# A change to a kernel

A Trainium2 kernel in raw Bass. Each change is traced through the code before it is run; then its result is given, and at the end why.

## The inputs

From the reference program:

~~~python
kernel_name = 'mk_lm_tower_d2_tok_ids512_r4_52d6c5'
~~~

The reference program's inputs, by name, type and shape:

~~~text
x: int32 [4, 1024]
mask_BS_i1_0: int32 [4, 1024]
L0_tok_tok_emb: float32 [8000, 128]
L0_tok_pos_emb: float32 [1024, 128]
L0_tok_Wq: float32 [2, 128, 128]
L0_tok_Wk: float32 [2, 128, 128]
L0_tok_Wv: float32 [2, 128, 128]
L0_tok_Wo: float32 [2, 128, 128]
L0_tok_bo: float32 [2, 128]
L0_tok_ln1_g: float32 [2, 128]
L0_tok_ln1_b: float32 [2, 128]
L0_tok_ln2_g: float32 [2, 128]
L0_tok_ln2_b: float32 [2, 128]
L0_tok_W1: float32 [2, 128, 512]
L0_tok_b1: float32 [2, 512]
L0_tok_W2: float32 [2, 512, 128]
L0_tok_b2: float32 [2, 128]
L0_attn_gamma: float32 [128]
L0_attn_beta: float32 [128]
L0_attn_w_xyz: float32 [128, 384]
L0_attn_b_xyz: float32 [384]
L0_attn_w_end: float32 [128, 128]
L0_attn_b_end: float32 [128]
L0_ffn_Wr: float32 [8, 128]
L0_ffn_W1: float32 [8, 512, 128]
L0_ffn_W2: float32 [8, 128, 512]
L1_attn_Wq: float32 [128, 128]
L1_attn_Wk: float32 [128, 64]
L1_attn_Wv: float32 [128, 64]
L1_ffn_gate_w: float32 [128, 16]
L1_ffn_gate_b: float32 [16]
L1_ffn_shared_w1: float32 [128, 192]
L1_ffn_shared_b1: float32 [192]
L1_ffn_shared_w2: float32 [96, 128]
L1_ffn_shared_b2: float32 [128]
L1_ffn_shared_act: float32 [5]
L1_ffn_expert_w1: float32 [16, 128, 192]
L1_ffn_expert_b1: float32 [16, 192]
L1_ffn_expert_w2: float32 [16, 96, 128]
L1_ffn_expert_b2: float32 [16, 128]
L1_ffn_expert_act: float32 [16, 5]
~~~

## The kernel

This version passes the check below. Parts that the changes do not touch are left out, as marked.

~~~python
from contextlib import ExitStack
import numpy as np
import concourse.bass as bass
from concourse import mybir
F32 = mybir.dt.float32
BF16 = mybir.dt.bfloat16
F32R = mybir.dt.float32r
I32 = mybir.dt.int32
ALU = mybir.AluOpType
ACT = mybir.ActivationFunctionType
AX_X = mybir.AxisListType.X
P = 128
B, T = 4, 1024
N = B * T
CH = 512
NCH = N // CH
# ... lines 17 to 52 left out
    before = dict(calls=0, mx=0, red=0, sc=0, items=0, qk=0, chain=0, init=0, oev=0, stores=0, z=0, rest_v=0, rest_p=0, rest_n=0)
# ... lines 54 to 59 left out
        g["links"] = sum(g["splits"])
        g["stores"] = 13
        g["rest"] = {"window": "nnn", "full": REST_FULL, "causal": REST_CAUSAL}[mode]
        g["z_parts"] = (0, 3) if mode == "window" else (0, 1, 2, 3)
        g["ahead"] = 1 if mode == "window" else 3
        g["evacs"] = 3 if mode == "window" else 1
        g["slots"] = 2 * SLOTS if mode == "window" else SLOTS
        g["late"], g["turn"] = mode == "full", {"window": 1, "full": 0, "causal": 6}[mode]
        g["fills"] = 5 if mode == "window" else 4
        before["calls"] += calls
        before["init"] += calls * g["fills"]
        before["stores"] += calls * (B // 2) * g["stores"]
        before["oev"] += calls * U * g["evacs"]
        before["z"] += calls * (U // 2) * len(g["z_parts"])
        for who in "vpn":
            before["rest_" + who] += calls * U * g["rest"].count(who)
        before["mx"] += calls * U * len(max_steps(g))
        before["red"] += calls * U * (len(max_steps(g)) + 1)
        before["sc"] += calls * U * g["steps"]
        before["items"] += calls * B * (n_qk + g["nt"] // 4)
        before["qk"] += calls * B * n_qk
        before["chain"] += calls * B * g["links"]
        out[mode] = g
    return out
def max_steps(g):
    if g["mode"] == "window":
        return [(4 * s, 0, CH) for s in range(3)]
    out = []
    for t in range(g["nt"]):
        end = (t + 1) * P if g["mode"] == "causal" else T
        out += [(t, k0, min(CH, end - k0)) for k0 in range(0, end, CH)]
    return out
def at(n, step=1):
    return (n + CREDIT) * step
def build(nc, A):
    with ExitStack() as ctx:
        def sb(name, shape, dt=F32):
            return ctx.enter_context(nc.sbuf_tensor(name, shape, dt))
        credited = []
        def sem(name):
            return ctx.enter_context(nc.semaphore(name))
        def sems(prefix, names, dma=()):
            made = {}
            for n in list(names) + list(dma):
                made[n] = sem(f"{prefix}_{n}")
                credited.append((made[n], 16 if n in dma else 1))
            return made
        def scratch(name, shape, dt=F32):
            return nc.dram_tensor(name, shape, dt, kind="Internal").ap()
        q_stack = scratch("q_stack", (U, STACK, 1152), BF16)
        k_stack = scratch("k_stack", (U, STACK + 3, 1184), BF16)
        v_scr = scratch("v_scr", (B, H, P, 12 * HD))
        z_scr = [scratch(f"z_scr{x}", (U, HD, T)) for x in range(4)]
        g0_scr = scratch("g0_scr", (N // P, E0, P))
        g1_scr = scratch("g1_scr", (N // P, E1, P))
        xT = sb("xT", [P, N])
        hT = sb("hT", [P, N])
        ident = sb("ident", [P, P])
        identb = sb("identb", [P, P], BF16)
        mean_w = sb("mean_w", [P, P])
        band_q = sb("band_q", [P, 4, P], BF16)
        band_k = sb("band_k", [P, 4, P - 2 * WIN], BF16)
        causal_q = sb("causal_q", [P, P], BF16)
        causal_k = sb("causal_k", [P, P], BF16)
        mask_f = sb("mask_f", [P, B, 1184], BF16)
        eps_t = sb("eps_t", [P, 1])
        one_t = sb("one_t", [P, 1])
        ones_row = sb("ones_row", [1, P])
        w_tok = sb("w_tok", [P, 4, P])
        w_tok1 = sb("w_tok1", [P, FF])
        w_tok2 = sb("w_tok2", [P, FB, P])
        vec_tok = sb("vec_tok", [P, 6])
        b1_tok = sb("b1_tok", [P, FB])
        w_a0 = sb("w_a0", [P, 4, P])
        vec_a0 = sb("vec_a0", [P, 5])
        bv_a0 = sb("bv_a0", [1, P])
        w_a1 = sb("w_a1", [P, 5, P])
        wr0 = sb("wr0", [P, E0])
        wr1 = sb("wr1", [P, E1])
        br1 = sb("br1", [E1, 1])
# ... lines 140 to 146 stand in the diff
            def take(shape, dt=F32, parts=P):
                n = int(np.prod(shape))
                words = n if dt in (F32, I32) else (n + 1) // 2
                v = work[0:parts, used[0]:used[0] + words]
                used[0] += words
                assert used[0] <= WORK, used[0]
                if dt != F32:
                    v = v.bitcast(dt)
                if len(shape) == 2:
                    v = v.rearrange("p (a b) -> p a b", a=shape[0])
                if len(shape) == 3:
                    v = v.rearrange("p (a b c) -> p a b c", a=shape[0], b=shape[1])
                return v
            return take
        bank = ctx.enter_context(nc.psum_tensor("bank", [P, 8, CH], F32))
        s_const = sem("const_ready")
        s_w = sem("weights_in")
        s_wl = sem("layer_weights_in")
        s_credit = sem("credit_given")
        s_pool = sem("masks_built")
        s_phase = sem("phase_end")
        s_settled = sem("settled")
        GEO = geometries()
        layer_phases = ("ln1", "qkv", "attn", "out", "ln2", "ffn")
        late_phases = ("ln3", "res", "ln4", "qkv0", "attn0", "out0", "ln5", "gate0", "moe",
                       "ln6", "qkv1", "attn1", "out1", "ln7", "gate1", "swi")
        def settled(eng):
            eng.sem_inc(s_settled, 1)
        def phase_end(eng, name, l=0):
            if name == "em":
                k = 1
            elif name in layer_phases:
                k = l * len(layer_phases) + (2 + layer_phases.index(name))
            else:
                k = 2 + LAYERS * len(layer_phases) + late_phases.index(name)
            settled(eng)
            eng.drain().then_inc(s_phase, 1)
            eng.wait_ge(s_phase, 5 * k)
            settled(eng)
        EM = sems("em", ["idx_f", "idx_T", "idx", "posed", "turned", "copied", "cur", "mask_rows"],
                  ["tok", "pos", "mask", "mask_out"])
        gathered = [sem(f"gathered{x}") for x in range(4)]
        TB = T // P
        take = area()
        em_tok = take([P], I32, 32)
        em_f = take([P], F32, 32)
        em_neg = take([P], F32, 32)
        em_idx = take([N // P], I32)
        em_cur = [take([TB], I32) for _ in range(2)]
        em_row = [take([P]) for _ in range(4)]
        em_sum = [take([P]) for _ in range(4)]
        em_pos = take([TB, P])
        em_mi = take([B, T], I32)
        em_mr = [take([3, 1184], BF16) for _ in range(B)]
        def em_batches(eng, body):
            with eng.Fori(0, B // 2) as i:
                for p in range(2):
                    body(2 * i + p, p)
        def em_sp(sp):
            sp.dma_start(em_tok, A["x"].rearrange("b (t p) -> (b t) p", p=P)).then_inc(EM["tok"], 16)
            sp.dma_start(em_pos, A["pos"].rearrange("(t p) d -> p t d", p=P)).then_inc(EM["pos"], 16)
            sp.dma_start(em_mi, A["mask"].partition_broadcast(P)).then_inc(EM["mask"], 16)
        def em_sp_mask(sp):
            for b in range(B):
                sp.wait_ge(EM["mask_rows"], at(3 * (b + 1) + 1))
                for h in range(H):
                    sp.dma_start(k_stack[b * H + h:b * H + h + 1, STACK:STACK + 3, :], em_mr[b][0:1, :, :]
                                 ).then_inc(EM["mask_out"], 16)
            sp.wait_ge(EM["mask_out"], at(B * H, 16))
        def em_pool(pool):
            pool.wait_ge(EM["idx"], at(1))
            def body(b, p):
                settled(pool)
                pool.tensor_copy(em_cur[p], em_idx[:, bass.ds(b * TB, TB)]).then_inc(EM["cur"], 1)
                pool.wait_ge(EM["cur"], at(b + 1))
                settled(pool)
                for t in range(TB):
                    g, n = t % 4, b * TB + t
                    pool.wait_ge(EM["posed"], at(n + 1 - 4))
                    settled(pool)
                    pool.indirect_dma_start(out=em_row[g], out_offset=None, in_=A["tok"],
                                            in_offset=bass.IndirectOffsetOnAxis(ap=em_cur[p][:, t:t + 1], axis=0),
# ... lines 229 to 269 left out
        def em_act(act):
            def body(b, p):
                for t in range(TB):
                    g, n = t % 4, b * TB + t
                    act.wait_ge(EM["turned"], at(n + 1))
                    act.activation(xT[:, bass.ds(n * P, P)], bank[:, g, 0:P], ACT.Copy).then_inc(EM["copied"], 1)
# ... lines 276 to 282 left out
        LN_NAMES = ["mean", "cent", "sq", "var", "log", "rstd", "vr", "vrr", "newton", "raw", "norm", "done"]
# ... lines 284 to 295 left out
        def ln_pool(pool, S, base):
            for c in range(NCH):
# ... lines 298 to 301 left out
                settled(pool)
                pool.tensor_scalar(t, t, -0.5, 1.5, ALU.mult, ALU.add).then_inc(S["newton"], 1)
        def ln_dve(v, S, base, src, gained=False):
            def norm(c):
                v.wait_ge(S["newton"], at(base + c + 1))
                v.wait_ge(S["raw"], at(base + c + 1))
                out = ln_n[:, c, :] if gained else hT[:, c * CH:(c + 1) * CH]
# ... lines 309 to 313 left out
            for c in range(NCH):
# ... lines 315 to 317 left out
                v.tensor_tensor(ln_n[:, c, :], ln_c[:, c, :], ln_r[:, c, :], ALU.mult).then_inc(S["raw"], 1)
# ... lines 319 to 321 left out
        def ln_act(act, S, base, gain, weights=None):
            def apply(c):
                act.wait_ge(S["norm"], at(base + c + 1))
                act.activation(hT[:, c * CH:(c + 1) * CH], ln_n[:, c, :], ACT.Identity,
                               bias=gain[1], scale=gain[0]).then_inc(S["done"], 1)
            settled(act)
# ... lines 328 to 333 left out
            for c in range(NCH):
# ... lines 335 to 339 left out
                if c == 3 and weights is not None:
                    act.wait_ge(s_wl, weights)
                    settled(act)
# ... lines 343 to 378 left out
        def qkv_pool(pool, S, l, g):
            R = QB[g["mode"]]
            def prepare(i, p):
# ... lines 382 to 384 left out
                settled(pool)
                main = pool.tensor_scalar(R["h"][:, p, g["pad"]:g["pad"] + T], hT[:, bass.ds(b * T, T)], 1.0,
# ... lines 387 to 391 left out
                pool.tensor_copy(R["h"][:, p, 0:g["pad"]],
                                 hT[:, bass.ds(b * T, 1)].broadcast_to([P, g["pad"]])).then_inc(S["h"], 1)
                pool.tensor_copy(R["h"][:, p, g["pad"] + T:g["nk"]],
                                 hT[:, bass.ds(b * T + T - 1, 1)].broadcast_to([P, g["nk"] - g["pad"] - T])
# ... lines 396 to 407 left out
        def qkv_pe(pe, S, l, g, wq, wk, wv, wq2=None, wk2=None, bv=None):
            R = QB[g["mode"]]
            items = qkv_items(g)
            def body(i, p, more):
                b = 2 * i + p
                for n, (kind, c, w) in enumerate(items):
# ... lines 414 to 426 left out
                    else:
                        x = hT[:, bass.ds(b * T + c, w)]
# ... lines 429 to 437 left out
        def qkv_act(act, S, l, g, bq=0.0, bk=0.0):
# ... lines 439 to 460 left out
        def qkv_dve(v, S, l, g):
# ... lines 462 to 469 left out
            def body(i, p, more):
# ... lines 471 to 478 left out
                for n, (kind, c, w) in enumerate(items[:n_qk(g)]):
# ... lines 480 to 490 left out
                    if g["mode"] == "window" and kind == "k":
                        link(v.tensor_tensor(f, f, mask_f[:, bass.ds(b, 1), c0:c0 + w].rearrange("p a t -> p (a t)"),
# ... lines 493 to 497 left out
        def qkv_sp(sp, S, l, g):
# ... lines 499 to 503 left out
            if g["mode"] == "window":
                sp.wait_ge(S["pads"], at(6 * (l + 1)))
                settled(sp)
            def body(i, p, more):
# ... lines 508 to 510 left out
                for j, part in enumerate(Q_PARTS):
                    sp.dma_start(q_stack[bass.ds(b * H, H), j * HD:(j + 1) * HD, 0:g["nq"]],
                                 R["qp"][p][:, part, 0:g["nq"]]).then_inc(stored, 16)
                sp.wait_ge(S["q"], at(g["before"]["qk"] + (n + 1) * n_qk(g)))
                for j, part in enumerate(K_PARTS):
                    sp.dma_start(k_stack[bass.ds(b * H, H), j * HD:(j + 1) * HD, 0:g["nk"]],
                                 R["kp"][p][:, part, 0:g["nk"]]).then_inc(stored, 16)
                sp.wait_ge(S["evac"], at(g["before"]["items"] + (n + 1) * len(items)))
                sp.dma_start(v_scr[bass.ds(b, 1), :, :, 0:g["nt"] * HD].rearrange("b h p x -> p (b h) x"),
# ... lines 520 to 548 left out
        AT_NAMES = ["init", "vpad", "vchain", "mx", "red", "neg", "mt", "split", "sc", "exp", "rest_v", "rest_p",
# ... lines 550 to 586 left out
        def attn_sp(sp, S, l, g):
            R = AB[g["mode"]]
            def load(i, j, start=False):
# ... lines 590 to 595 left out
                sp.dma_start(R["q"][0:STACK, j, :],
                             q_stack[bass.ds(u, 1), :, 0:g["nq"]].rearrange("u r t -> (u r) t")).then_inc(s, 16)
                sp.dma_start(R["k"][0:rows, j, :],
                             k_stack[bass.ds(u, 1), 0:rows, 0:g["nk"]].rearrange("u r t -> (u r) t")).then_inc(s, 16)
                sp.dma_start(R["vc"][:, j, :, :].rearrange("p t d -> p (t d)"),
                             v_flat[bass.ds(u, 1), :, 0:g["nt"] * HD].rearrange("u p x -> (u p) x")).then_inc(s, 16)
            def row(i, j):
                s = slot_sem(S, "row", j)
                sp.wait_ge(S["split"], at(first(g, l) + g["slots"] * i + j + 1))
# ... lines 605 to 607 left out
            def store(i, j):
                u, s = g["slots"] * i + j, slot_sem(S, "z", j)
                sp.wait_ge(S["oev"], at(g["before"]["oev"] + (l * U + u + 1) * g["evacs"]))
                for x in g["z_parts"]:
                    z = R["z"][x * HD:(x + 1) * HD, j % 2, 0:T]
                    if g["mode"] == "causal":
                        sp.dma_start(scrambled(z_scr[x])[bass.ds(u, 1), :, :, :].rearrange("u s h r -> (u h) s r"),
                                     z.rearrange("p (s r) -> p s r", s=8)).then_inc(s, 16)
                    else:
                        sp.dma_start(z_scr[x][bass.ds(u, 1), :, :].rearrange("u d t -> (u d) t"), z).then_inc(s, 16)
# ... lines 618 to 639 left out
        def attn_pool(pool, S, l, g):
# ... lines 641 to 647 left out
            for x, (tile, value) in enumerate(fills):
                pool.memset(tile, value).then_inc(S["init"], 1)
                pool.wait_ge(S["init"], at(g["before"]["init"] + l * g["fills"] + x + 1))
                settled(pool)
            def values(i, j, fresh=False):
                u = first(g, l) + g["slots"] * i + j
                pool.wait_ge(slot_sem(S, "load", j), loads_in(g, l, i, j))
                settled(pool)
                v = R["vc"][:, j, :, :]
                if g["mode"] == "window":
                    if not fresh:
                        pool.wait_ge(S["pv"], at(step_no(g, l, i, j, 0) - 3 * g["steps"]))
                        settled(pool)
# ... lines 661 to 663 left out
                def link(x, ins):
                    ins.then_inc(S["vchain"], 1)
                    pool.wait_ge(S["vchain"], at(links + x))
                    settled(pool)
# ... lines 668 to 674 left out
            def split(i, j):
# ... lines 676 to 678 left out
                settled(pool)
                rest = R["a"][0:g["nt"], j % 4, 0:g["qt"]]
                part = [R["ap"][0:g["nt"], j % 4, x, 0:g["qt"]] for x in range(3)]
                def link(x, ins):
                    ins.then_inc(S["chain"], 1)
                    pool.wait_ge(S["chain"], at(links + x))
                    settled(pool)
# ... lines 686 to 688 left out
                pool.tensor_tensor(part[2], rest, part[1], ALU.subtract).then_inc(S["split"], 1)
            def body(i, j, ahead, more):
                for t in range(g["steps"]):
                    if g["rest"][t] == "p":
                        make_rest(pool, S, l, g, i, j, t)
                    if more and t == 1 and g["late"]:
                        split(i + (j + 1) // g["slots"], (j + 1) % g["slots"])
# ... lines 696 to 699 left out
            if g["late"]:
                split(0, 0)
# ... lines 702 to 821 left out
        def attn_act(act, S, l, g):
            R = AB[g["mode"]]
            ring = 3 if g["mode"] == "window" else 4
            settled(act)
# ... lines 826 to 863 left out
        def attn_dve(v, S, l, g):
# ... lines 865 to 886 left out
            def split(i, j):
# ... lines 888 to 904 left out
                v.sem_inc(S["split"], 1)
# ... lines 906 to 908 left out
            def body(i, j, ahead, more):
                i2, j2 = i + (j + 2) // g["slots"], (j + 2) % g["slots"]
                for t in range(g["steps"]):
                    now = max_slice(g, t) if ahead else []
                    if more and t == 0 and g["late"]:
                        split(i + (j + 1) // g["slots"], (j + 1) % g["slots"])
# ... lines 915 to 920 left out
                    if ahead and t == g["turn"] and not g["late"]:
                        split(i2, j2)
            for j in range(2):
                for s in range(len(MS)):
                    maximum(0, j, s)
                if j == 0 or not g["late"]:
                    split(0, j)
# ... lines 928 to 939 left out
        OU_NAMES = ["n1", "n2", "log", "rec", "dr", "newton", "raw", "z", "mm", "x"]
# ... lines 941 to 945 left out
        def out_sp(sp, S, l, scramble=False, parts=True):
# ... lines 947 to 960 left out
        def out_act(act, S, l, parts=True):
            settled(act)
# ... lines 963 to 971 left out
        def out_pool(pool, S, l, parts=True):
            for c in range(NCH):
# ... lines 974 to 982 left out
                settled(pool)
                pool.tensor_scalar(ou_t[:, g, :], ou_t[:, g, :], -1.0, 2.0, ALU.mult, ALU.add
                                   ).then_inc(S["newton"], 1)
        def out_dve(v, S, l, bias, project=True, parts=True):
            def raw(c):
# ... lines 988 to 995 left out
                v.tensor_tensor(ou_z[:, g, :], ou_n[:, g, :], ou_r[:, g, :], ALU.mult).then_inc(S["raw"], 1)
            def z(c):
                n, g = l * NCH + c, c % OR
                v.wait_ge(S["raw"], at(n + 1))
# ... lines 1000 to 1011 left out
            for c in range(NCH + 3):
                if c >= 3:
                    add(c - 3)
                if c < NCH:
                    raw(c)
# ... lines 1017 to 1028 left out
        def ffn_pe(pe, S, l):
            def up(c, g):
                for k in range(FB):
                    pe.wait_ge(S["act"], at((l * NCH + c) * FB + k + 1 - 4))
                    pe.matmul(bank[:, k, :], w_tok1[:, k * P:(k + 1) * P], hT[:, bass.ds(c * CH, CH)],
# ... lines 1034 to 1059 left out
        def ffn_dve(v, S, l):
            with v.Fori(0, NCH // 2) as i:
                for g in range(2):
                    v.wait_ge(S["down"], at(l * NCH + 2 * i + g + 1))
                    x = xT[:, bass.ds((2 * i + g) * CH, CH)]
# ... lines 1065 to 1067 left out
        take = area()
        ga_l = take([2, CH])
        ga_buf = [take([NT_ * E1]) for _ in range(6)]
        ga_m = [take([NT_]) for _ in range(4)]
        ga_out = take([4, P])
        GA_NAMES = ["mm", "lg", "turn", "tok", "chain", "shift", "exp", "gates", "rows", "copied"]
        GA_DMA = ["out"]
        def gate_views(E):
            return [x[:, 0:NT_ * E].rearrange("p (t e) -> p t e", e=E) for x in ga_buf]
        def gate_pe(pe, S, E, wr):
            with pe.Fori(0, NCH // 2) as i:
                for g in range(2):
                    n = 2 * i + g
                    pe.wait_ge(S["lg"], at(n + 1 - 2))
                    pe.matmul(bank[0:E, g, :], wr, hT[:, bass.ds(n * CH, CH)], start=True, stop=True
                              ).then_inc(S["mm"], 1)
                    pe.wait_ge(S["lg"], at(n + 1))
                    pe.wait_ge(S["tok"], at(n + 1 - 2))
                    settled(pe)
                    for t in range(4):
                        last = pe.transpose(bank[:, 2 + g, t * E:(t + 1) * E], ga_l[0:E, g, t * P:(t + 1) * P],
                                            ident[0:E, 0:E])
                    last.then_inc(S["turn"], 1)
            pe.wait_ge(S["gates"], at(1))
            for x in range(NT_ * E // P):
                last = pe.transpose(bank[:, 4, x * P:(x + 1) * P], ga_buf[5][:, x * P:(x + 1) * P], ident[:, :])
            last.then_inc(S["rows"], 1)
        def gate_act(act, S, E, bias):
            with act.Fori(0, NCH // 2) as i:
                for g in range(2):
                    n = 2 * i + g
                    act.wait_ge(S["mm"], at(n + 1))
                    act.wait_ge(S["turn"], at(n + 1 - 2))
                    act.activation(ga_l[0:E, g, :], bank[0:E, g, :], ACT.Identity, bias=bias).then_inc(S["lg"], 1)
            key = gate_views(E)[1]
            act.wait_ge(S["shift"], at(1))
            act.activation(key, key, ACT.Exp).then_inc(S["exp"], 1)
        def gate_dve(v, S, E):
            lt, key, order, first, second, w = gate_views(E)
            count = [0]
            def link(ins):
                ins.then_inc(S["chain"], 1)
                count[0] += 1
                v.wait_ge(S["chain"], at(count[0]))
            def wide(x):
                return x.unsqueeze(2).broadcast_to([P, NT_, E])
            def pick(one, source, top):
                link(v.tensor_reduce(top, source, AX_X, ALU.max))
                link(v.tensor_tensor(key, source, wide(top), ALU.is_equal))
                link(v.tensor_tensor(key, key, order, ALU.mult))
                link(v.tensor_reduce(ga_m[2], key, AX_X, ALU.max))
                link(v.tensor_tensor(one, order, wide(ga_m[2]), ALU.is_equal))
            for e in range(E):
                link(v.memset(order[:, :, e:e + 1], float(E - e)))
            with v.Fori(0, NCH // 2) as i:
                for g in range(2):
                    n = 2 * i + g
                    v.wait_ge(S["turn"], at(n + 1))
                    v.tensor_copy(ga_buf[0][:, bass.ds(n * 4 * E, 4 * E)], bank[:, 2 + g, 0:4 * E]
                                  ).then_inc(S["tok"], 1)
            v.wait_ge(S["tok"], at(NCH))
            pick(first, lt, ga_m[0])
            link(v.tensor_scalar(w, first, -1.0, 1.0, ALU.mult, ALU.add))
            link(v.tensor_tensor(w, w, lt, ALU.mult))
            link(v.scalar_tensor_tensor(out=w, in0=first, scalar=-BIG, in1=w, op0=ALU.mult, op1=ALU.add))
            pick(second, w, ga_m[1])
            link(v.tensor_tensor(w, first, second, ALU.add))
            link(v.tensor_tensor(key, lt, wide(ga_m[0]), ALU.subtract))
            v.sem_inc(S["shift"], 1)
            v.wait_ge(S["exp"], at(1))
            link(v.tensor_tensor(key, key, w, ALU.mult))
            link(v.tensor_reduce(ga_m[2], key, AX_X, ALU.add))
            link(v.reciprocal(ga_m[3], ga_m[2]))
            v.tensor_tensor(w, key, wide(ga_m[3]), ALU.mult).then_inc(S["gates"], 1)
            v.wait_ge(S["rows"], at(1))
            n = NT_ * E // P
            v.tensor_copy(ga_out[:, 0:n, :], bank[:, 4, 0:n * P].rearrange("p (a b) -> p a b", a=n)
                          ).then_inc(S["copied"], 1)
        def gate_sp(sp, S, E, scr):
            sp.wait_ge(S["copied"], at(1))
# ... lines 1148 to 1154 stand in the diff
        W_PIECES = 4
        def split_sizes(which):
            return (E0 * FF, 2 * (E1 + 1) * I1)[which]
        def w_part(which, x):
            n = split_sizes(which)
            return r_work[:, x * n:(x + 1) * n]
        def h_part(p, x):
            return r_work[:, 8192 + (2 * p + x) * CH:8192 + (2 * p + x + 1) * CH]
        def weights_split(pool, which):
            n = split_sizes(which) // W_PIECES
            high, low = w_part(which, 0), w_part(which, 1)
            pool.wait_ge(SPLIT["raw"], at(1 if which == 0 else 3, 16))
            for x in range(W_PIECES):
                c = slice(x * n, (x + 1) * n)
                pool.tensor_scalar(high[:, c], raw_w[:, c], 1.0, None, ALU.mult).then_inc(SPLIT["w_high"], 1)
            for x in range(W_PIECES):
                c = slice(x * n, (x + 1) * n)
                pool.wait_ge(SPLIT["w_high"], at(which * W_PIECES + x + 1))
# ... lines 1173 to 1179 stand in the diff
        def split_product(pe, out, high, low, p):
            pe.matmul(out, high, h_part(p, 0), start=True, stop=False)
            pe.matmul(out, high, h_part(p, 1), start=False, stop=False)
            return pe.matmul(out, low, h_part(p, 0), start=False, stop=True)
        def chunk_pairs(eng, body):
            with eng.Fori(0, NCH // 2 - 1) as i:
                for p in range(2):
                    body(i, p, 2)
            for p in range(2):
                body(NCH // 2 - 1, p, 1 - p)
        take = area()
        mo_r = take([2, FB, CH])
        mo_g = take([4, CH])
        mo_t = take([2, CH])
        MO_NAMES = ["up", "act", "down", "t", "x"]
        MO_DMA = ["g0", "g1", "g2", "g3"]
        def moe_sp(sp, S):
            with sp.Fori(0, NCH) as c:
                for e in range(E0):
                    sp.wait_ge(S["t"], at(c * E0 + e + 1 - 4))
                    sp.dma_start(mo_g[:, e % 4, :].rearrange("p (t q) -> p t q", t=4),
                                 g0_scr[bass.ds(c * 4, 4), e, :].partition_broadcast(P)
                                 ).then_inc([S["g0"], S["g1"], S["g2"], S["g3"]][e % 4], 16)
        def moe_pool(pool):
            def body(i, p, left):
                if left == 2:
                    pool.wait_ge(MO["up"], at((2 * i + p + 1) * E0 * FB))
                    settled(pool)
                    input_split(pool, 0, i + 1, p)
            input_split(pool, 0, 0, 0)
            input_split(pool, 0, 0, 1)
            chunk_pairs(pool, body)
        def moe_pe(pe, S):
            def up(i, p, e):
                c = 2 * i + p
                if e == 0:
                    pe.wait_ge(SPLIT["h_low"], at(c + 1))
                for k in range(FB):
                    pe.wait_ge(S["act"], at((c * E0 + e) * FB + k + 1 - 4))
                    w = slice(e * FF + k * P, e * FF + (k + 1) * P)
                    split_product(pe, bank[:, k, :], w_part(0, 0)[:, w], w_part(0, 1)[:, w], p).then_inc(S["up"], 1)
            def down(c, e):
                n = c * E0 + e
                pe.wait_ge(S["t"], at(n + 1 - 2))
                for k in range(FB):
                    pe.wait_ge(S["act"], at(n * FB + k + 1))
                    last = pe.matmul(bank[:, 4 + e % 2, :], w_e2[:, e, k, :], mo_r[:, e % 2, k, :],
                                     start=(k == 0), stop=(k == FB - 1))
                last.then_inc(S["down"], 1)
            def body(i, p, left):
                for e in range(E0):
                    if e < E0 - 1:
                        up(i, p, e + 1)
                    elif left:
                        up(i + p, 1 - p, 0)
                    down(2 * i + p, e)
            up(0, 0, 0)
            chunk_pairs(pe, body)
        def moe_act(act, S):
            settled(act)
            act.preload_act_table(ACT.Gelu)
            with act.Fori(0, NCH) as c:
                for e in range(E0):
                    n = c * E0 + e
                    act.wait_ge(S["down"], at(n + 1 - 2))
                    for k in range(FB):
                        act.wait_ge(S["up"], at(n * FB + k + 1))
                        act.activation(mo_r[:, e % 2, k, :], bank[:, k, :], ACT.Gelu).then_inc(S["act"], 1)
        def moe_dve(v, S):
            with v.Fori(0, NCH) as c:
                for e in range(E0):
                    n = c * E0 + e
                    v.wait_ge(S["down"], at(n + 1))
                    v.wait_ge([S["g0"], S["g1"], S["g2"], S["g3"]][e % 4], at(c * 2 + e // 4 + 1, 16))
                    v.wait_ge(S["x"], at(n + 1 - 2))
                    v.tensor_tensor(mo_t[:, e % 2, :], bank[:, 4 + e % 2, :], mo_g[:, e % 4, :],
                                    ALU.mult).then_inc(S["t"], 1)
                    v.wait_ge(S["t"], at(n + 1))
                    x = xT[:, bass.ds(c * CH, CH)]
                    v.tensor_tensor(x, x, mo_t[:, e % 2, :], ALU.add).then_inc(S["x"], 1)
# ... lines 1260 to 1303 left out
        def swi_sp(sp, S):
# ... lines 1305 to 1308 left out
            with sp.Fori(0, NCH) as c:
                sp.wait_ge(S["down"], at(c * KB))
                sp.dma_start(sw_cw[0:E1, :].rearrange("e (t q) -> e t q", t=4),
                             g1_scr[bass.ds(c * 4, 4), :, :].rearrange("t e q -> e t q")).then_inc(S["cw"], 16)
                for k in range(GB):
                    sp.wait_ge(S["u"], at(c * GB + k + 1 - 4))
                    for r, n, e in segments(k):
                        sp.dma_start(sw_g[r:r + n, k % 4, :].rearrange("p (t q) -> p t q", t=4),
                                     g1_scr[bass.ds(c * 4, 4), e, :].partition_broadcast(n)
                                     ).then_inc([S["g0"], S["g1"], S["g2"], S["g3"]][k % 4], 16)
        def swi_pool(pool, S):
            pool.memset(sw_cw[0:E2, :], 1.0).then_inc(S["ones"], 1)
            def body(i, p, left):
# ... lines 1322 to 1328 left out
                if left == 2:
                    pool.wait_ge(S["hu"], at((c + 1) * KB))
                    settled(pool)
# ... lines 1332 to 1335 left out
        def swi_pe(pe, S):
            def hidden(i, p, k):
                m, c = rows(k), 2 * i + p
                if k == 0:
                    pe.wait_ge(SPLIT["h_low"], at(NCH + c + 1))
# ... lines 1341 to 1395 left out
        def swi_dve(v, S):
            raw = sw_p[:, 5:7, :]
            v.wait_ge(S["w"], at(3, 16))
            v.scalar_tensor_tensor(out=sw_c, in0=raw, scalar=-1.0, in1=raw, op0=ALU.mult,
                                   op1=ALU.max).then_inc(S["prep"], 1)
            v.wait_ge(S["prep"], at(3))
            v.scalar_tensor_tensor(out=sw_c, in0=raw, scalar=0.0, in1=sw_c, op0=ALU.max,
# ... lines 1403 to 1431 left out
            def chunk(c, more):
# ... lines 1433 to 1439 left out
                x = xT[:, bass.ds(c * CH, CH)]
# ... lines 1441 to 1449 left out
        FI = sems("fi", ["staged", "turned", "copied"], ["out0", "out1"])
        def fin_dve(v):
            with v.Fori(0, NCH // 2) as i:
                for g in range(2):
                    v.wait_ge(FI["turned"], at(2 * i + g + 1 - 2))
                    v.tensor_copy(fi_s[:, g, :], xT[:, bass.ds((2 * i + g) * CH, CH)]).then_inc(FI["staged"], 1)
# ... lines 1456 to 1469 left out
        def fin_sp(sp):
            with sp.Fori(0, NCH // 2) as i:
                for g in range(2):
                    sp.wait_ge(FI["copied"], at(2 * i + g + 1))
                    sp.dma_start(A["out"][bass.ds((2 * i + g) * CH, CH), :].rearrange("(t q) d -> q t d", q=P),
# ... lines 1475 to 1479 left out
        LN = sems("ln", LN_NAMES)
        QKV = sems("qkv", QK_NAMES, QK_DMA)
        AT = sems("attn", AT_NAMES, AT_DMA)
        OU = sems("out", OU_NAMES, OU_DMA)
        FT = sems("ffn_tok", FF_NAMES)
        G0, G1 = (sems(x, GA_NAMES, GA_DMA) for x in ("gate0", "gate1"))
        MO = sems("moe", MO_NAMES, MO_DMA)
        SW = sems("swi", SW_NAMES, SW_DMA)
        RE = sems("res", ["x"])
# ... lines 1489 to 1502 left out
        def _(sp):
# ... lines 1504 to 1510 left out
            with sp.Fori(0, LAYERS) as l:
                for dst, src in ((w_tok, A["tok_w"]), (w_tok1, A["tok_w1"]), (w_tok2, A["tok_w2"]),
                                 (vec_tok, A["tok_v"]), (b1_tok, A["tok_b1"])):
                    shape = "o p a b -> (o p) a b" if len(dst.shape) == 3 else "o p a -> (o p) a"
                    s = src[bass.ds(l, 1)]
# ... lines 1516 to 1536 left out
            sp.dma_start(raw_w, A["e1"].rearrange("p e f -> p (e f)")).then_inc(SPLIT["raw"], 16)
# ... lines 1538 to 1549 left out
            for x, src in enumerate((A["sw1g"], A["sw1u"])):
                sp.dma_start(raw_w[:, x * ROWS:(x + 1) * ROWS], src).then_inc(SPLIT["raw"], 16)
# ... lines 1552 to 1643 left out
        def _(pe):
# ... lines 1645 to 1665 left out
            ln_pe(pe, LN, ln_at(5), hT)
# ... lines 1667 to 1696 left out
        def _(v):
# ... lines 1698 to 1716 left out
            with v.Fori(0, NCH) as c:
                x = xT[:, bass.ds(c * CH, CH)]
                v.tensor_tensor(x, x, hT[:, bass.ds(c * CH, CH)], ALU.add).then_inc(RE["x"], 1)
            v.wait_ge(RE["x"], at(NCH))
            phase_end(v, "res")
            ln_dve(v, LN, ln_at(5), hT, gained=True)
# ... lines 1723 to 1871 left out
~~~

## The check

Each version is built for the chip and then run in the instruction-level simulator with its race detector on. The run must end, and the outputs must be finite and agree with the reference within bounds. A version can fail by a data race, a semaphore race, a deadlock, NaN or inf, wrong values, a read of memory that it has not written, or a refusal by the build. The simulator fills memory that was never written with NaN and refuses most reads of bytes that still belong to an earlier tile.

## Change 1, to the kernel above

~~~diff
--- before.py
+++ after.py
@@ -140,7 +140,8 @@
         w_e2 = sb("w_e2", [P, E0, FB, P])
         vr_all = sb("vr_all", [P, SLOTS, T // P, Z_ROWS], F32R)
         r_work = sb("r_work", [P, 10 * 1024], F32R)
-        WORK = 21 * 1024
+        h_chunk = sb("h_chunk", [P, CH])
+        WORK = 21 * 1024 - CH
         work = sb("work", [P, WORK])
         def area():
             used = [0]
@@ -1148,7 +1149,7 @@
             sp.dma_start(scr.rearrange("t e p -> (t e) p").rearrange("(x r) p -> r x p", r=P),
                          ga_out[:, 0:NT_ * E // P, :]).then_inc(S["out"], 16)
             sp.wait_ge(S["out"], at(1, 16))
-        SPLIT = sems("split", ["w_high", "w_low", "h_high", "h_low"], ["raw"])
+        SPLIT = sems("split", ["w_high", "w_low", "h_in", "h_high", "h_low"], ["raw"])
         take = area()
         take([5 * 1024])
         raw_w = take([E0 * FF])
@@ -1173,7 +1174,12 @@
                 pool.tensor_tensor(low[:, c], raw_w[:, c], high[:, c], ALU.subtract).then_inc(SPLIT["w_low"], 1)
         def input_split(pool, which, i, p):
             c = 2 * i + p
-            h = hT[:, bass.ds(c * CH, CH)]
+            h = h_chunk[:, :]
+            pool.wait_ge(SPLIT["h_low"], at(which * NCH + c))
+            settled(pool)
+            pool.tensor_copy(h, hT[:, bass.ds(c * CH, CH)]).then_inc(SPLIT["h_in"], 1)
+            pool.wait_ge(SPLIT["h_in"], at(which * NCH + c + 1))
+            settled(pool)
             pool.tensor_scalar(h_part(p, 0), h, 1.0, None, ALU.mult).then_inc(SPLIT["h_high"], 1)
             pool.wait_ge(SPLIT["h_high"], at(which * NCH + c + 1))
             pool.tensor_tensor(h_part(p, 1), h, h_part(p, 0), ALU.subtract).then_inc(SPLIT["h_low"], 1)
~~~

### Trace

1. The diff, hunk by hunk.
 - Hunk 1 adds `h_chunk = sb("h_chunk", [P, CH])`, 512 fp32 words per partition, and lowers `WORK` from 21504 to 20992 words.
 - Hunk 2 adds the name `h_in` to the non-DMA list of `SPLIT`.
 - Hunk 3 makes `input_split` wait on `h_low`, copy an `hT` chunk into `h_chunk` on Pool with an `h_in` increment, wait on `h_in`, and then run the old two instructions from `h_chunk`. It adds two `settled(pool)` calls. No PSUM bank is touched.

2. Space. `h_chunk` takes 512 * 4 = 2048 bytes per partition. `work` shrinks by 512 * 4 = 2048 bytes. The SBUF sum is therefore unchanged, and only `take`, on an area above `WORK`, can object. The printed areas include:
 - The raw_w area holds 5120 words plus E0*FF. `h_part` starts at 8192 in `r_work`, behind two w_parts, so E0*FF is about 4096 and the sum about 9216.
 - The MoE area is `mo_r` 2*FB*512, with FB = 4 from banks 0 to 3 and 4 + e%2. That is 4096 words, plus 2048 and 1024, or 7168.
 - `em_mi` is 4096 words, with smaller pieces around it.
 
 All printed areas lie far below 20992. The LN, QKV, attention and SwiGLU areas are left out, so their sums cannot be formed, and nothing printed shows one above 20992.

3. Is `h_in` usable before its first increment? `sems` creates it and appends it to `credited` with step 1, as for its neighbours. The lines that hand out the credit are left out; `at(n)` adds the same `CREDIT` for every name in that list. Besides the credit, only the copy in `input_split` increments `h_in`, so no other increment can meet its wait.

4. Order of calls in MoE. `moe_pool` calls `input_split(pool, 0, 0, 0)` and `(0, 0, 1)`, giving c = 0 and 1. `chunk_pairs` then runs i = 0..2 with left 2, giving c = 2i + 2 + p: 2, 3, 4, 5, 6, 7. The tail calls pass left = 1 and 0, so no split runs. The calls ascend without gaps.

5. Can the new first wait hang?
 - For c = 0 it asks `h_low` for `at(0)`, which is the credit alone.
 - For c = 1 it asks for `at(1)`, given by the subtract of c = 0.
 - For c = 4 (i = 1, p = 0) it asks for `at(4)`, and subtracts 0 to 3 give it.
 - For c = 7 it asks for `at(7)`, and seven subtracts precede it.
 - For `which` = 1 and c = 0 it asks for `at(8)`, which the eight MoE splits supply.
 
 The SwiGLU call lines are left out, but the printed PE wait `at(NCH + c + 1)` fits the same count. Each wait depends on earlier Pool work only, so it closes no cycle.

6. `h_chunk` has one buffer. Can a later copy overwrite it under a reader? Its readers are `tensor_scalar` and the subtract. The subtract starts after the `h_high` wait, so when its `h_low` increment arrives both reads are finished. The next copy waits for exactly that count. WAR is ordered by `pool.wait_ge(SPLIT["h_low"], at(which * NCH + c))`.

7. Read after write. The Trainium skill on GPSIMD warns that consecutive Pool instructions are no barrier between Q7 cores, and asks for a wait on the completion semaphore where one reads what a different core wrote in the one before. Here `tensor_copy(...).then_inc(SPLIT["h_in"], 1)` is followed by the wait at `at(which * NCH + c + 1)`: 1 for c = 0, 5 for c = 4, 16 for the final SwiGLU chunk. Both readers come after that wait.

8. Did moving the read of `hT` expose it? The copy sits where the scalar read stood, in the same phase, and the two later reads of `hT` vanish. The `h_part` writes still follow `pool.wait_ge(MO["up"], ...)` for MoE, and the `hu` wait for SwiGLU, because those precede the call. PE still waits on `h_low`, which now comes later but at an unchanged count.

9. Legality and values. Pool reads and writes SBUF only. The copy is fp32 to fp32 on 128 partitions with a register offset, as `qkv_pool` also uses on `hT`. Values are unchanged, and the high and low parts see the same numbers. All 512 columns are written before being read. One semaphore is added; the skill gives 256 per core, and the full count cannot be formed from the printed lines.

10. Weighing. The riskiest new access is the reuse of single-buffered `h_chunk`, and the `h_low` wait before the copy closes it. The remaining doubt is an unseen area exceeding the smaller `WORK`, which would be a build refusal. The forecast is a pass.

Verdict before the run: it passes the check (chance of passing: 83 in 100).

### Result

The version passed the check.

## Why change 1 passed

A near version failed with a data race:

~~~text
RaceCondition: Single-core race (core 0)
WRITE(h_chunk) without proper synchronization with prior op READ(h_chunk) which is Pool instruction #867, but this WRITE is only synchronized with Pool instructions through #866.
Prior Instruction I-3660 :  PL TensorTensor wait:S[split_h_high]>=5 out=[dt.float32r@r_work_set+8704:[[10240, 128], [1, 512]]] in=[dt.float32@h_chunk_set:[[512, 128], [1, 512]], dt.float32r@r_work_set+8192:[[10240, 128], [1, 512]]] op=AluOpType.subtract  update:S[split_h_low]++1
Current Instruction I-3661 :  PL TensorCopy out=[dt.float32@h_chunk_set:[[512, 128], [1, 512]]] in=[dt.float32@hT_set+512:[[4096, 128], [1, 512]]]  update:S[split_h_in]++1
~~~

From that version to this one:

~~~diff
--- before.py
+++ after.py
@@ -1176,4 +1176,6 @@
             c = 2 * i + p
             h = h_chunk[:, :]
+            pool.wait_ge(SPLIT["h_low"], at(which * NCH + c))
+            settled(pool)
             pool.tensor_copy(h, hT[:, bass.ds(c * CH, CH)]).then_inc(SPLIT["h_in"], 1)
             pool.wait_ge(SPLIT["h_in"], at(which * NCH + c + 1))
~~~

The weak place is `h_chunk`, declared once as `[P, CH]` and refilled for every chunk. Each call overwrites it with `pool.tensor_copy(h, hT[:, bass.ds(c * CH, CH)])`, while the previous call's subtract reads it.

The line that keeps this right is `pool.wait_ge(SPLIT["h_low"], at(which * NCH + c))`. The subtract increments `h_low` on completion, and it began after the `h_high` wait, so this count means both readers of the old chunk are done.

The near version lacks exactly that wait and its `settled(pool)`. Its message names the pair: I-3660, the subtract reading `h_chunk_set` and raising `split_h_low`, then I-3661, the TensorCopy writing it from `hT_set+512`. That offset is chunk c = 1, and `r_work_set+8192` and `+8704` are `h_part(0, 0)` and `h_part(0, 1)`, so the reader is chunk 0. The copy was ordered only through Pool instruction #866, while the reader is #867.

The deciding rule comes from the message: Pool program order alone does not order that write after the read. The skill's GPSIMD page likewise calls for a semaphore wait where one Pool instruction reads what a different core wrote in the one before. The fill itself is ordered before its readers by the `h_in` wait. Chip behaviour was not run.

The trace in hindsight. The forecast was right. Step 6 decided it, asking whether a later copy can overwrite `h_chunk` under a reader and closing it with the `h_low` wait; the near version's message confirms that pair. Counts hold: chunks 0 and 1, then 2 to 7; `h_low` asks 0, 1, 4, 7 and 8 before credit. The printed wait `S[split_h_high]>=5` is `at(1)` for chunk 0, so the credit is 4. Step 2 left unseen areas open, step 3 the unseen credit lines, step 5 the unseen SwiGLU calls, and step 9 the semaphore total. The pass settles these for the build and simulator: the smaller `WORK` fits, the credit works, no wait hangs and the semaphores suffice.

To carry over. When a change stages data through a single reused buffer on Pool, check for a completion wait on the last reader before the refill, as well as one on the fill before the reads.
